# A change to a kernel

A Trainium2 kernel in raw Bass. Each change is traced through the code before it is run; then its result is given, and at the end why.

## The kernel

This version passes the check below. Parts that the changes do not touch are left out, as marked.

~~~python
from contextlib import ExitStack
import concourse.bass as bass
from concourse import mybir
ALU = mybir.AluOpType
ACT = mybir.ActivationFunctionType
F32 = mybir.dt.float32
F16 = mybir.dt.float16
BF16 = mybir.dt.bfloat16
U32 = mybir.dt.uint32
AX_X = mybir.AxisListType.X
ds = bass.ds
P = 128
EPS = 1e-5
WS = 8.0
PBIAS = 6.931471805599453
def build(nc, L0_attn_x, L0_attn_W, L0_ffn_Wr, L0_ffn_br, L0_ffn_ln_g, L0_ffn_ln_b, L0_ffn_W1, L0_ffn_b1,
          L0_ffn_W2, L0_ffn_b2, L1_attn_wq, L1_attn_wk, L1_attn_wv, L1_attn_wo, L1_ffn_router_w,
          L1_ffn_router_b, L1_ffn_w1, L1_ffn_b1, L1_ffn_w2, L1_ffn_b2, out):
    B, S, D = L0_attn_x.shape
    NT = B * S // P
    TB = 4
    N = TB * P
    NB = NT // TB
    JT = S // P
    E0, _, F0 = L0_ffn_W1.shape
    E1, _, F1 = L1_ffn_w1.shape
    SCORE = 1.0 / float((D / 16) ** 0.5)
    assert D == P and NB == 2 * B and JT == 2 * TB and E0 * F0 == E1 * F1 and E0 == JT
    G = 2
    GT = NT // G
    GB = GT // TB
    QG = -(-(GT + E0 - 1) // TB)
    ST = QG * TB
    QUADS = G * QG
    NI0 = F0 // P
    NI1 = F1 // P
# ... lines 37 to 42 left out
    with ExitStack() as ctx:
        def sb(name, shape, dt=F32):
            return ctx.enter_context(nc.sbuf_tensor(name, shape, dt))
        def sem(name):
            return ctx.enter_context(nc.semaphore(name))
        ps = ctx.enter_context(nc.psum_tensor("ps", [P, 8, N], F32))
        x = sb("x", [P, NT, D])
        xT_hi = sb("xT_hi", [P, NT * P], F16)
        xT_lo = sb("xT_lo", [P, NT * P], F16)
# ... lines 52 to 61 left out
        b2 = sb("b2", [E1, D])
# ... lines 63 to 74 left out
        stage_b = sb("stage_b", [P, EF])
        pw_raw = sb("pw_raw", [P, 4, D])
        pw_hi = sb("pw_hi", [P, 4, D], F16)
        pw_lo = sb("pw_lo", [P, 4, D], F16)
        held = sb("held", [P, 1])
        mv = sb("mv", [P, NT, 2])
        sd = sb("sd", [P, NT])
        r0 = sb("r0", [P, NT])
        nt1 = sb("nt1", [P, NT])
        nt2 = sb("nt2", [P, NT])
# ... lines 85 to 90 stand in the diff
        agg8 = sb("agg8", [P, JT, 2])
        st8 = sb("st8", [P, JT, 6])
        xn = sb("xn", [P, JT, P])
# ... lines 94 to 115 left out
        pos = sb("pos", [P, NT], U32)
        tex = sb("tex", [P, G * ST], mybir.dt.int32)
        gate = sb("gate", [P, NT])
# ... lines 119 to 126 left out
        xT32 = sb("xT32", [P, 2, N])
# ... lines 128 to 142 left out
        cT = xT32
# ... lines 144 to 147 left out
        q_hi, q_lo, k_hi, k_lo = (qk[:, n * S:(n + 1) * S] for n in range(4))
# ... lines 149 to 163 left out
        yg = h_parts[:].rearrange("p a q c n -> p (a q c n)").bitcast(F32).rearrange("p (t d) -> p t d", d=D)
# ... lines 165 to 176 left out
        in_x = [sem(f"in_x{b}") for b in range(B)]
# ... lines 178 to 185 left out
        n1 = sem("n1")
        n2 = sem("n2")
        a_t = sem("a_t")
# ... lines 189 to 194 left out
        r_exp = sem("r_exp")
        oh_done = sem("oh_done")
        pre_mm = sem("pre_mm")
# ... lines 198 to 204 stand in the diff
        xg_done = sem("xg_done")
        xghi_done = sem("xghi_done")
        xglo_done = sem("xglo_done")
# ... lines 208 to 211 left out
        s2_mm = sem("s2_mm")
        y_low = sem("y_low")
        y_cp = sem("y_cp")
        yadd = sem("yadd")
# ... lines 216 to 221 left out
        x2_in = sem("x2_in")
        y_out = sem("y_out")
        pool_const = sem("pool_const")
        pool_zero = sem("pool_zero")
        consts = sem("consts")
# ... lines 227 to 232 stand in the diff
        sqrt_done = sem("sqrt_done")
        normed = sem("normed")
        transposed = sem("transposed")
        hi_made = sem("hi_made")
        t32_made = sem("t32_made")
        lo_made = sem("lo_made")
# ... lines 239 to 245 left out
        routed_mm = sem("routed_mm")
# ... lines 247 to 252 left out
        b2_added = sem("b2_added")
        ew_hi = sem("ew_hi")
        ew_lo = sem("ew_lo")
# ... lines 256 to 263 left out
        acc_done = sem("acc_done")
# ... lines 265 to 269 left out
        qk_lo = sem("qk_lo")
# ... lines 271 to 275 left out
        p_exp = sem("p_exp")
        p_hi_even = sem("p_hi_even")
# ... lines 278 to 289 left out
        x3_done = sem("x3_done")
        x_in = L0_attn_x.rearrange("b (j p) d -> b p j d", p=P)
        x2_nat = x2_dram.rearrange("b (j p) d -> b p j d", p=P)
        x2_per = x2_dram.rearrange("b (e j) d -> b e (j d)", j=JT)
# ... lines 294 to 299 stand in the diff
        PAIRS = QUADS // 2
        @block.sync
        def _(sp):
            for b in range(B):
                sp.dma_start(x[:, JT * b:JT * (b + 1), :], x_in[b]).then_inc(in_x[b], 16)
                if b == 0:
                    sp.dma_start(W_raw[:], L0_attn_W).then_inc(in_W, 16)
            for dst, src in (
# ... lines 308 to 311 left out
                    (b2[:], L1_ffn_b2),
                    (ln_g[:], L0_ffn_ln_g.rearrange("(p a) -> p a", a=1)),
                    (ln_b[:], L0_ffn_ln_b.rearrange("(p a) -> p a", a=1))):
                sp.dma_start(dst, src).then_inc(in_small, 16)
            sp.wait_ge(rows_zero, 1)
            for row in (0, ROW_LO):
                sp.dma_start(b1_raw[row:row + E0], L0_ffn_b1).then_inc(in_rows, 16)
                sp.dma_start(b2_raw[row:row + E0], L0_ffn_b2).then_inc(in_rows, 16)
            sp.dma_start(stage_a[:].rearrange("p (e f) -> p e f", e=E0), L0_ffn_W1.rearrange("e d f -> d e f")).then_inc(in_w1, 16)
            sp.dma_start(stage_b[:].rearrange("p (e f) -> p e f", e=E0),
                         L0_ffn_W2.rearrange("e (p c) d -> p e (c d)", p=P)).then_inc(in_w2, 16)
            sp.wait_ge(zeroed, 4)
            for g in range(G):
                for k in range(ST // JT):
                    sp.dma_start(xs_dram[g].rearrange("(k p r) d -> k p (r d)", p=P, r=JT)[k], zeros).then_inc(zinit, 16)
            for n, w in enumerate((L1_attn_wq, L1_attn_wk, L1_attn_wv, L1_attn_wo)):
                sp.dma_start(pw_raw[:, n, :], w).then_inc(in_pw, 16)
            for q in range(QUADS + 2):
                if q < QUADS:
                    g, k = q // QG, q % QG
                    if k == 0:
                        sp.wait_ge(scattered[g], 16 * GT)
                    if q >= 2:
                        sp.wait_ge(xs_tr, q - 1)
                    sp.dma_start(xs_t[:, q % 2], xs_dram[g][k * N:(k + 1) * N, :].rearrange("(t p) d -> p t d", p=P)).then_inc(in_xs[q % 2], 16)
                if q == 2:
                    sp.wait_ge(ew_lo, 2)
                    sp.dma_start(stage_a[:].rearrange("p (e f) -> p e f", e=E1), L1_ffn_w1.rearrange("e d f -> d e f")).then_inc(in_w1, 16)
                    sp.dma_start(stage_b[:].rearrange("p (e f) -> p e f", e=E1),
                                 L1_ffn_w2.rearrange("e (p c) d -> p e (c d)", p=P)).then_inc(in_w2, 16)
                if q >= 2:
                    g, k = (q - 2) // QG, (q - 2) % QG
# ... lines 344 to 360 stand in the diff
            nc.gpsimd.memset(ident[:], 0.0).then_inc(pool_zero, 1)
            nc.gpsimd.memset(tri_bf[:], 1.0).then_inc(pool_zero, 1)
            nc.gpsimd.memset(notfirst[:], 1.0).then_inc(pool_zero, 1)
            nc.gpsimd.memset(qk_room[:], 0.0).then_inc(rows_zero, 1)
            nc.gpsimd.iota(iota_i[:], [[1, E1]], channel_multiplier=0).then_inc(pool_zero, 1)
# ... lines 366 to 387 left out
            pool.wait_ge(zinit, 16 * G * (ST // JT))
            for g in range(G):
                pool.wait_ge(pos_done, g + 1)
                for t in range(g * GT, (g + 1) * GT):
                    nc.gpsimd.indirect_dma_start(xs_dram[g], bass.IndirectOffsetOnAxis(pos[:, t:t + 1], 0), xn_tile(t),
                                                 None).then_inc(scattered[g], 16)
            for g in range(G):
                for par in range(2):
# ... lines 396 to 402 stand in the diff
                                    w1_hi[:].rearrange("d (e c p) -> d e c p", e=E1, c=NI1), ALU.subtract).then_inc(ew_lo, 1)
            nc.gpsimd.tensor_tensor(w2_lo[:, W2_AT:], raw_w2, w2_hi[:, W2_AT:], ALU.subtract).then_inc(ew_lo, 1)
            nc.gpsimd.tensor_tensor(w2_lo[:, 0:W2_AT], raw_w2[:, EF // P - W2_AT:], w2_hi[:, 0:W2_AT],
                                    ALU.subtract).then_inc(ew_lo, 1)
            def probabilities(b):
                for v in range(1, 2 * JT, 2):
                    pool.wait_ge(p_hi_odd, b * JT + v // 2 + 1)
                    nc.gpsimd.tensor_tensor(pr_lo[:, v // JT, v % JT, :], prob32[v % 4], pr_hi[:, v // JT, v % JT, :],
                                            ALU.subtract).then_inc(p_lo_odd, 1)
            probabilities(0)
            with pool.Fori(1, B) as b:
                probabilities(b)
            def low_parts(f):
                for q in range(QS):
                    s = f * QS + q
                    pool.wait_ge(hhi_odd, s + 1)
                    if not (isinstance(f, int) and s < QS):
                        pool.wait_ge(g2_done, s - QS + 1)
                    nc.gpsimd.tensor_tensor(h_lo[:, q, 1, :], h32[:, (q % 2) * 2 + 1, :], h_hi[:, q, 1, :],
                                            ALU.subtract).then_inc(hlo_odd, 1)
# ... lines 423 to 426 left out
        def _(act):
            act.wait_ge(pool_const, POOL_CONSTS)
            act.wait_ge(in_W, 16)
# ... lines 430 to 439 stand in the diff
                    act.wait_ge(hg_done, j + 1)
                    after(act, scanned, j - 1)
                    hidden, gates_in = ps[:, 4 + 2 * h, :], ps[:, 5 + 2 * h, :]
                    nc.scalar.activation(wA[:, h, :], gates_in, ACT.Sigmoid, scale=-1.0 / WS)
                    nc.scalar.activation(wB[:, h, :], gates_in, ACT.Sigmoid, scale=1.0 / WS)
# ... lines 445 to 453 stand in the diff
            deviations(ve[:], everything)
            for i in range(NB):
                act.wait_ge(p_t, i + 1)
                after(act, rt_mm, i - 1)
                nc.scalar.copy(xT32[:, i % 2, :], ps[:, i % 2, :]).then_inc(p_t32, 1)
            for g in range(G):
                act.wait_ge(shifted, g + 1)
                nc.scalar.activation(ex0[:], exm0[:], ACT.Exp).then_inc(r_exp, 1)
            def features(q, par):
                act.wait_ge(xs_tr, q + 1)
                after(act, xglo_done, q - 1)
                nc.scalar.activation(xg[:, par, :], ps[:, par, :], ACT.Identity, scale=ln_g[:], bias=ln_b[:]).then_inc(xg_done, 1)
                act.wait_ge(xg_done, q + 1)
                after(act, s1_mm, (q - 1) * TB)
                nc.scalar.copy(xg_hi[:, par], xg[:, par, :]).then_inc(xghi_done, 1)
# ... lines 469 to 476 left out
            def split_first(n, E, NI):
                w1v = stage_a[:].rearrange("d (e p c) -> d e c p", e=E, c=NI)
                act.wait_ge(in_w1, 16 * (n + 1))
                nc.scalar.mul(w1_hi[:].rearrange("d (e c p) -> d e c p", e=E, c=NI), w1v, WS).then_inc(ew_hi, 1)
                act.wait_ge(in_w2, 16 * (n + 1))
                nc.scalar.mul(w2_hi[:, W2_AT:], raw_w2, WS).then_inc(ew_hi, 1)
                if n == 1:
                    nc.scalar.mul(w2_hi[:, 0:W2_AT], raw_w2[:, EF // P - W2_AT:], WS).then_inc(ew_hi, 1)
            split_first(0, E0, NI0)
            act.wait_ge(in_rows, 64)
            nc.scalar.mul(b1_rowsv, b1_rawv, WS).then_inc(rows_hi, 1)
            nc.scalar.mul(b2_rows[:], b2_raw, WS * WS).then_inc(rows_hi, 1)
# ... lines 489 to 496 left out
            def experts():
                def steps(f):
                    for q in range(QS):
                        s = f * QS + q
                        for ic in range(NI1):
                            slot = (q % 2) * 2 + ic
                            act.wait_ge(g1_done, s * NI1 + ic + 1)
                            if not (isinstance(f, int) and s < 2):
                                act.wait_ge((hlo_done, hlo_odd)[ic], s - 1)
                            e = (f % (E1 // QS)) * QS + q
                            nc.scalar.activation(h32[:, slot, :], ps[:, slot, :], ACT.Gelu, scale=1.0 / WS,
                                                 bias=b1[:, ds(e, 1), ic]).then_inc(act_done, 1)
                        act.wait_ge(act_done, s * NI1 + 1)
                        if not (isinstance(f, int) and s < QS):
                            act.wait_ge(g2_done, s - QS + 1)
                        nc.scalar.copy(h_hi[:, q, 0, :], h32[:, (q % 2) * 2, :]).then_inc(hhi_done, 1)
                steps(0)
                with act.Fori(1, STEPS // QS) as f:
# ... lines 515 to 532 stand in the diff
            def queries_keys(b):
                for m in range(4):
                    act.wait_ge(qk_mm, b * 4 + m + 1)
# ... lines 536 to 542 stand in the diff
                for qt in range(JT):
                    act.wait_ge(o_rcp, b * JT + qt + 1)
                    nc.scalar.activation(o32[:, qt, :], ps[:, 6 + qt % 2, 0:D], ACT.Identity,
                                         scale=osum[:, qt:qt + 1]).then_inc(o_norm, 1)
                act.wait_ge(o_norm, b * JT + JT)
                after(act, wo_mm, b)
                nc.scalar.copy(o_hi, o32[:]).then_inc(o_hi_done, 1)
            def probabilities(b):
                for u in range(2 * JT + 1):
                    if u < 2 * JT:
                        act.wait_ge(st_mm, b * 2 * JT + u + 1)
                        after(act, (p_lo_even, p_lo_odd)[u % 2], b * JT + u // 2 - 1)
                        nc.scalar.activation(prob32[u % 4], ps[:, u % 4, :], ACT.Exp, bias=pbias_c[:]).then_inc(p_exp, 1)
                    if u % 2 == 1:
                        v = u - 1
                        act.wait_ge(p_exp, b * 2 * JT + v + 1)
                        if v == 0:
                            after(act, pv_mm, b * JT)
                        nc.scalar.copy(pr_hi[:, v // JT, v % JT, :], prob32[v % 4]).then_inc(p_hi_even, 1)
                    if u in (7, 9):
                        hc = (u - 7) // 2
                        act.wait_ge(vp_mm, b * 2 + hc + 1)
# ... lines 565 to 570 stand in the diff
                normalised(b - 1)
                probabilities(b)
# ... lines 573 to 583 stand in the diff
                    after(act, b2_mm, i - 1)
                    nc.scalar.copy(cT[0:E1, i % 2, :], ps[0:E1, 6 + i % 2, :]).then_inc(cT_cp, 1)
            for g in range(G):
# ... lines 587 to 590 left out
            transposed_weights(G - 1)
            experts()
        @block.vector
        def _(dve):
            dve.wait_ge(W_hi_done, 1)
            nc.vector.scalar_tensor_tensor(out=W_lo[:], in0=W_raw[:], scalar=WS, in1=W_hi[:], op0=ALU.mult,
                                           op1=ALU.subtract).then_inc(W_split, 1)
            def wait_alone(semaphore, value):
                dve.wait_ge(semaphore, value)
                nc.vector.memset(held[:], 0.0)
            def split_experts():
# ... lines 602 to 608 left out
                ins.then_inc(ew_lo, 1)
                nc.vector.scalar_tensor_tensor(out=w2_lo[:, W2_AT:], in0=raw_w2, scalar=WS, in1=w2_hi[:, W2_AT:],
                                               op0=ALU.mult, op1=ALU.subtract).then_inc(ew_lo, 1)
# ... lines 612 to 616 left out
            TT, TS, STT = nc.vector.tensor_tensor, nc.vector.tensor_scalar, nc.vector.scalar_tensor_tensor
            def token_statistics(b):
                for t in range(JT):
                    ins = nc.vector.bn_stats(st8[:, t, :], x[:, b * JT + t, :])
                link(ins)
                for t in range(JT):
                    ins = nc.vector.bn_aggr(mv[:, b * JT + t, :], st8[:, t, :])
                counted[0] += 1
                ins.then_inc(mv_ready, 1)
                dve.wait_ge(mv_ready, counted[0])
            def inverse_root(res, variance, cols, n):
                dve.wait_ge(sqrt_done, n)
                link(nc.vector.reciprocal(r0[:, cols], sd[:, cols]))
                link(TT(nt1[:, cols], r0[:, cols], r0[:, cols], ALU.mult))
# ... lines 631 to 636 stand in the diff
            for b in range(B):
# ... lines 638 to 644 stand in the diff
                    link(TT(wC[:, h, :], wC[:, h, :], wD[:, h, :], ALU.max))
                    link(TT(wB[:, h, :], wB[:, h, :], wC[:, h, :], ALU.mult))
                    after(dve, back_t, i - 1)
                    nc.vector.tensor_tensor_scan(hT[:, h, :], wA[:, h, :], wB[:, h, :], 0.0 if h == 0 else hT[:, 0, N - 1:N],
                                                 ALU.mult, ALU.add).then_inc(scanned, 1)
                    dve.wait_ge(scanned, i + 1)
                j = i + 2
                if 0 <= j < NB:
# ... lines 653 to 664 stand in the diff
                    xb = x[:, j * TB:(j + 1) * TB, :].rearrange("p t d -> p (t d)")
                    TT(xb, ps[:, 2 + j % 2, :], xb, ALU.add).then_inc(x_added, 1)
                    dve.wait_ge(x_added, j + 1)
                    if j % 2 == 1:
                        token_statistics(j // 2)
            inverse_root(rs, mv[:, :, 1], everything, 2)
            link(TT(nt1[:], rs[:], rs[:], ALU.mult))
            TT(ve[:], mv[:, :, 1], nt1[:], ALU.mult).then_inc(ve_ready, 1)
            inverse_root(rs2, ve[:], everything, 3)
            link(STT(out=unscale[:], in0=ve[:], scalar=EPS, in1=rs2[:], op0=ALU.add, op1=ALU.mult))
            link(TT(rs[:], rs[:], rs2[:], ALU.mult))
            dve.wait_ge(a_t, NB)
            for i in range(NB):
                for t in range(i * TB, (i + 1) * TB):
                    ins = normal(xn_tile(t), t, rs)
# ... lines 680 to 682 left out
            def route(g):
                tiles = slice(g * GT, (g + 1) * GT)
                dve.wait_ge(rt_mm, GB * (g + 1))
# ... lines 686 to 689 left out
                TT(exm0[:], lg0[:], over(top0[:], GT, E0), ALU.subtract).then_inc(shifted, 1)
# ... lines 691 to 694 left out
                TT(oh_bf[:], iob, over(first0[:], GT, E0), ALU.is_equal).then_inc(oh_done, 1)
# ... lines 696 to 700 left out
            def sort_positions(g):
# ... lines 702 to 718 left out
                nc.vector.tensor_copy(pos[:, g * GT:(g + 1) * GT], posf[:]).then_inc(pos_done, 1)
                link(TT(big[:].rearrange("p e j -> p j e"), ends[:].unsqueeze(1).to_broadcast([P, ST, E0]),
                        jf[:].unsqueeze(2).to_broadcast([P, ST, E0]), ALU.is_le))
                tiles = slice(g * ST, (g + 1) * ST)
                link(nc.vector.tensor_reduce(texf[:, tiles], big[:].rearrange("p e j -> p j e"), AX_X, ALU.add))
                link(TS(texf[:, tiles], texf[:, tiles], float(E0 - 1), None, ALU.min))
                nc.vector.tensor_copy(tex[:, tiles], texf[:, tiles]).then_inc(tex_done, 1)
# ... lines 726 to 735 left out
            STT(out=b1_rowsv[low], in0=b1_rawv[low], scalar=WS, in1=b1_rowsv[low], op0=ALU.mult,
                op1=ALU.subtract).then_inc(rows_lo, 1)
            STT(out=b2_rows[low], in0=b2_raw[low], scalar=WS * WS, in1=b2_rows[low], op0=ALU.mult,
                op1=ALU.subtract).then_inc(rows_lo, 1)
            def features(q, par):
                dve.wait_ge(xghi_done, q + 1)
                TT(xg_lo[:, par], xg[:, par, :], xg_hi[:, par], ALU.subtract).then_inc(xglo_done, 1)
# ... lines 743 to 745 left out
            def output(q, par, pair):
                dve.wait_ge(s2_mm, q * TB + 2 * pair + 2)
# ... lines 748 to 753 left out
                TT(low, y[:, :, 0], low, ALU.add).then_inc(y_cp, 1)
            def quad(q, par, next_features=True):
                for t in range(TB):
                    if t % 2 == 0 and not (isinstance(q, int) and q == 0):
# ... lines 758 to 761 left out
                    STT(out=s_lo[:, t].rearrange("p c n -> p (c n)"), in0=ps[:, 2 + t, :], scalar=0.0,
                        in1=s_hi[:, t].rearrange("p c n -> p (c n)"), op0=ALU.max, op1=ALU.subtract).then_inc(slo_done, 1)
            dve.wait_ge(tex_done, G)
# ... lines 765 to 768 left out
                for par in range(2):
                    quad(p * 2 + par, par)
            quad(QUADS - 2, 0)
# ... lines 772 to 800 stand in the diff
                        in1=pw_hi[:].rearrange("p n d -> p (n d)"), op0=ALU.mult, op1=ALU.subtract).then_inc(pw_lo_done, 1)
            def experts():
                def accumulate(s, q):
                    dve.wait_ge(g2_done, s + 1)
                    if not (isinstance(s, int) and s == 0):
                        dve.wait_ge(acc_done, s)
                    for t in range(TB):
                        tile = (s // E1) * TB + t
                        xt = x[:, ds(tile, 1), :].rearrange("p a d -> p (a d)")
                        ins = nc.vector.scalar_tensor_tensor(out=xt, in0=ps[:, 4 + q, t * P:(t + 1) * P],
                                                             scalar=comb[:, ds(s * TB + t, 1)], in1=xt,
                                                             op0=ALU.mult, op1=ALU.add)
                    ins.then_inc(acc_done, 1)
                def steps(f):
                    for q in range(QS):
                        s = f * QS + q
                        dve.wait_ge(act_done, s * NI1 + 2)
                        if not (isinstance(f, int) and s < QS):
# ... lines 819 to 821 left out
                        nc.vector.tensor_tensor(h_lo[:, q, 0, :], h32[:, (q % 2) * 2, :], h_hi[:, q, 0, :],
                                                ALU.subtract).then_inc(hlo_done, 1)
                        if not (isinstance(f, int) and s < LAG):
                            accumulate(s - LAG, q % 2)
                steps(0)
                with dve.Fori(1, STEPS // QS) as f:
                    steps(f)
# ... lines 829 to 842 stand in the diff
                    after(dve, st_mm, b * 2 * JT)
                if values:
                    after(dve, o_norm, (b - 1) * JT)
                for qt in range(JT):
                    if scores:
# ... lines 848 to 854 left out
                    if scores:
                        dve.wait_ge(max_done, b * JT + qt + 1)
                        TS(dg[:, qt, :], ident[:], nmax[:, qt:qt + 1], -1.0, ALU.mult, ALU.mult).then_inc(diag_done, 1)
                if values:
                    dve.wait_ge(o_hi_done, b)
                    TT(o_lo, o32[:], o_hi, ALU.subtract).then_inc(o_lo_done, 1)
            def residual(b):
# ... lines 862 to 882 stand in the diff
                    dve.wait_ge(p_exp, b * 2 * JT + v + 2)
                    nc.vector.tensor_copy(pr_hi[:, v // JT, v % JT + 1, :], prob32[(v + 1) % 4]).then_inc(p_hi_odd, 1)
                    dve.wait_ge(p_hi_even, b * JT + v // 2 + 1)
                    TT(pr_lo[:, v // JT, v % JT, :], prob32[v % 4], pr_hi[:, v // JT, v % JT, :],
                       ALU.subtract).then_inc(p_lo_even, 1)
                    if v == 6 and previous:
                        residual(b - 1)
                    if v in (8, 10):
                        hc = (v - 8) // 2
                        dve.wait_ge(vp_hi, b * 2 + hc + 1)
# ... lines 893 to 913 stand in the diff
                link(TT(lg, raw, br[1][:].unsqueeze(1).to_broadcast([P, GT, E1]), ALU.add))
                for t in range(GT):
# ... lines 916 to 920 left out
                TT(exm, lg, over(top[:, :, 0], GT, E1), ALU.subtract).then_inc(shifted1, 1)
                link(nc.vector.tensor_copy(idf[:], idx[:]))
                iob = iota_e[:].unsqueeze(1).to_broadcast([P, GT, E1])
                for k in range(4):
                    ins = TT(eqk[:, k], iob, over(idf[:, :, k], GT, E1), ALU.is_equal)
                link(ins)
                link(TT(eqk[:, 0:2], eqk[:, 0:2], eqk[:, 2:4], ALU.add))
                link(TT(eqk[:, 0], eqk[:, 0], eqk[:, 1], ALU.add))
                dve.wait_ge(exp_done, g + 1)
                link(TT(num, ex, eqk[:, 0], ALU.mult))
                link(nc.vector.tensor_reduce(den[:], num, AX_X, ALU.add))
                link(nc.vector.reciprocal(rden[:], den[:]))
                TT(cw[:, g], num, over(rden[:], GT, E1), ALU.mult).then_inc(c_ready, 1)
                dve.wait_ge(c_ready, g + 1)
                for k in range(GB):
                    i = g * GB + k
                    cv = comb[:, i * E1 * TB:(i + 1) * E1 * TB].rearrange("p (e t) -> p t e", t=TB)
# ... lines 938 to 948 stand in the diff
        def _(pe):
            mm = nc.tensor.matmul
            def product(out, a, b, last=True):
                mm(out, a[0], b[0], start=True, stop=False)
                mm(out, a[0], b[1], start=False, stop=False)
                return mm(out, a[1], b[0], start=False, stop=last)
# ... lines 955 to 960 left out
            for i in range(-3, NB):
# ... lines 962 to 966 left out
                if 0 <= j < NB:
# ... lines 968 to 972 left out
                    product(ps[:, bank + 1, :], (W_hi[:, D:2 * D], W_lo[:, D:2 * D]), xi).then_inc(hg_done, 1)
                j = i + 3
                if j < NB:
                    pe.wait_ge(n1, j + 1)
# ... lines 977 to 979 left out
            pe.wait_ge(x_added, NB)
# ... lines 981 to 993 left out
            for g in range(G):
# ... lines 995 to 997 left out
                mm(ps[:, 2 + g, 256:256 + GT * E0], ones_bf[:], oh, start=True, stop=True).then_inc(pre_mm, 1)
            def turned(q, par):
                pe.wait_ge(in_xs[par], 16 * (q // 2 + 1) if isinstance(q, int) else (q - par) * 8 + 16)
# ... lines 1001 to 1018 left out
            def output(q, t, par, expert):
# ... lines 1020 to 1030 left out
                ins.then_inc(s2_mm, 1)
# ... lines 1032 to 1045 left out
            pe.wait_ge(tex_done, G)
            pe.wait_ge(ew_lo, 2)
# ... lines 1048 to 1057 left out
            def turned_block(i, k):
                pe.wait_ge(normed, k * NB + i + 1)
                if i >= 4:
                    pe.wait_ge(lo_made, k * NB + i - 3)
                turn([xh[:, i % 2, t, :] for t in range(TB)], i % 4, transposed)
            def experts():
                def first(f, q):
                    s = f * QS + q
                    blk = f // (E1 // QS)
                    e = (f % (E1 // QS)) * QS + q
                    xi = (xT_hi[:, ds(blk * N, N)], xT_lo[:, ds(blk * N, N)])
                    for ic in range(NI1):
                        if not (isinstance(f, int) and s < 2):
                            pe.wait_ge(act_done, s * NI1 + ic - 3)
                        w = ds((e * NI1 + ic) * P, P)
                        product(ps[:, (q % 2) * 2 + ic, :], (w1_hi[:, w], w1_lo[:, w]), xi).then_inc(g1_done, 1)
                def second(f, q):
                    s = f * QS + q - LAG
                    e = (f % (E1 // QS)) * QS + q
# ... lines 1077 to 1083 stand in the diff
                        o = ps[:, 4 + q % 2, tok]
                        for ic in range(NI1):
                            both = w2_parts[:, ds(e * NI1 + ic, 1)].rearrange("p a h n -> p (a h n)")
                            mm(o, h_hi[:, buf, ic, tok], both[:, 0:P], start=ic == 0, stop=False)
# ... lines 1088 to 1094 stand in the diff
                        second(0, q)
                with pe.Fori(1, STEPS // QS) as f:
                    for q in range(QS):
                        first(f, q)
# ... lines 1099 to 1102 left out
            pe.wait_ge(y_cp, QUADS * 2)
# ... lines 1104 to 1106 left out
            for i in range(NB):
                turned_block(i, 0)
            pe.wait_ge(pw_lo_done, 1)
            pe.wait_ge(lo_made, NB)
            def queries_keys(b):
                for m in range(4):
# ... lines 1113 to 1121 stand in the diff
                    pe.wait_ge(qk_hi, b * 4 + 4)
                    after(pe, p_exp, b * 2 * JT)
                if values:
# ... lines 1125 to 1131 stand in the diff
                            pe.wait_ge(max_done, b * JT + qt - 1)
                        for h in range(2):
                            ins = mm(ps[:, 2 * (qt % 2) + h, :], q_hi[:, qt * P:(qt + 1) * P], k_hi[:, h * N:(h + 1) * N],
                                     start=True, stop=True)
                        ins.then_inc(sn_mm, 1)
                    if values:
# ... lines 1138 to 1141 left out
                        for kt in range(JT):
                            ph, pl = pr_hi[:, qh, kt, t * P:(t + 1) * P], pr_lo[:, qh, kt, t * P:(t + 1) * P]
                            mm(o, ph, v_hi[:, kt, :], start=kt == 0, stop=False)
                            mm(o, ph, v_lo[:, kt, :], start=False, stop=False)
# ... lines 1146 to 1153 left out
            def shifted_scores(b, previous=True):
                pe.wait_ge(diag_done, b * JT + JT)
                pe.wait_ge(qk_lo, b * 4 + 4)
                for u in range(2 * JT):
# ... lines 1158 to 1167 left out
                    if u in (5, 7):
                        hc = (u - 5) // 2
                        for t in range(TB):
                            cols = ds(b * S + (hc * TB + t) * P, P)
# ... lines 1172 to 1183 left out
            pe.wait_ge(x3_done, B)
            for i in range(NB + 1):
# ... lines 1186 to 1188 left out
                if j >= 0:
                    pe.wait_ge(t32_made, j + 1)
                    for t in range(TB):
                        k = (j % GB) * TB + t
                        ins = mm(ps[:, 4 + j // GB, k * E1:(k + 1) * E1], xT32[:, j % 2, t * P:(t + 1) * P], Wr[1][:],
                                 start=True, stop=True)
                    ins.then_inc(routed_mm, 1)
            pe.wait_ge(lo_made, 2 * NB)
            for i in range(NB + 1):
                if i < NB:
                    g = i // GB
                    pe.wait_ge(c_ready, g + 1)
                    after(pe, cT_cp, i - 1)
                    for t in range(TB):
                        ins = nc.tensor.transpose(ps[0:E1, 6 + i % 2, t * P:(t + 1) * P], cw[:, g, (i % GB) * TB + t, :], ident[:])
                    ins.then_inc(cT_mm, 1)
# ... lines 1205 to 1213 stand in the diff
_INS = ["L0_attn_x", "L0_attn_W", "L0_ffn_Wr", "L0_ffn_br", "L0_ffn_ln_g", "L0_ffn_ln_b", "L0_ffn_W1", "L0_ffn_b1",
        "L0_ffn_W2", "L0_ffn_b2", "L1_attn_wq", "L1_attn_wk", "L1_attn_wv", "L1_attn_wo", "L1_ffn_router_w",
        "L1_ffn_router_b", "L1_ffn_w1", "L1_ffn_b1", "L1_ffn_w2", "L1_ffn_b2"]
# ... lines 1217 to 1234 left out
~~~

## The check

Each version is built for the chip and then run in the instruction-level simulator with its race detector on. The run must end, and the outputs must be finite and agree with the reference within bounds. A version can fail by a data race, a semaphore race, a deadlock, NaN or inf, wrong values, a read of memory that it has not written, or a refusal by the build. The simulator fills memory that was never written with NaN and refuses most reads of bytes that still belong to an earlier tile.

## Change 1, to the kernel above

~~~diff
--- before.py
+++ after.py
@@ -85,6 +85,7 @@
         nt3 = sb("nt3", [P, NT])
         rs = sb("rs", [P, NT])
         rs2 = sb("rs2", [P, NT])
+        nmr = sb("nmr", [P, NT])
         ve = sb("ve", [P, NT])
         unscale = sb("unscale", [P, NT])
         xh = sb("xh", [P, 2, TB, P])
@@ -198,7 +199,7 @@
         pos_done = sem("pos_done")
         tex_done = sem("tex_done")
         scattered = [sem(f"scattered{g}") for g in range(G)]
-        gath = [sem(f"gath{g}") for g in range(G)]
+        gath = [sem(f"gath{b}") for b in range(B)]
         in_xs = [sem("in_xs0"), sem("in_xs1")]
         y_st = [sem("y_st0"), sem("y_st1")]
         xs_tr = sem("xs_tr")
@@ -227,6 +228,7 @@
         W_split = sem("W_split")
         W_hi_done = sem("W_hi_done")
         mv_ready = sem("mv_ready")
+        scale_ready = sem("scale_ready")
         stats = sem("stats")
         aggr = sem("aggr")
         mv_copied = sem("mv_copied")
@@ -294,6 +296,8 @@
         out_per = out.rearrange("b (e j) d -> b e (j d)", j=JT)
         block = ctx.enter_context(nc.Block())
         POOL_CONSTS = 12
+        def b2_bank(i):
+            return i if i < GB else 4 + i % 2
         def after(engine, semaphore, count):
             if not (isinstance(count, int) and count <= 0):
                 engine.wait_ge(semaphore, count)
@@ -344,17 +348,18 @@
                     sp.wait_ge(y_cp, 2 * (q - 1))
                     sp.dma_start(ys_dram[g][k * N:(k + 1) * N, :].rearrange("(t p) d -> p t d", p=P),
                                  ysb[:, q % 2, :].rearrange("p (t d) -> p t d", t=TB)).then_inc(y_st[q % 2], 16)
-            sp.wait_ge(yadd, G)
+            sp.wait_ge(yadd, B)
             for b in range(B):
                 sp.dma_start(x2_nat[b], x[:, JT * b:JT * (b + 1), :]).then_inc(x2_out, 16)
             sp.wait_ge(x2_out, 16 * B)
             sp.wait_ge(ew_lo, 5)
             for b in range(B):
                 sp.dma_start(stage_a[:, b * S:(b + 1) * S], x2_per[b]).then_inc(x2_in, 16)
-            sp.wait_ge(acc_done, NB * E1)
-            for b in range(B):
-                sp.dma_start(out_per[b], x[:, JT * b:JT * (b + 1), :].rearrange("p j d -> p (j d)")).then_inc(y_out, 16)
-            sp.wait_ge(y_out, 16 * B)
+            for i in range(NB):
+                sp.wait_ge(acc_done, (i + 1) * E1)
+                sp.dma_start(out_per[i // 2][:, (i % 2) * N:(i % 2 + 1) * N],
+                             x[:, TB * i:TB * (i + 1), :].rearrange("p j d -> p (j d)")).then_inc(y_out, 16)
+            sp.wait_ge(y_out, 16 * NB)
         @block.gpsimd
         def _(pool):
             I32 = mybir.dt.int32
@@ -396,7 +401,7 @@
                     pool.wait_ge(y_st[par], 16 * (QG // 2) * (g + 1))
                 for t in range(g * GT, (g + 1) * GT):
                     nc.gpsimd.indirect_dma_start(yg[:, t, :], None, ys_dram[g],
-                                                 bass.IndirectOffsetOnAxis(pos[:, t:t + 1], 0)).then_inc(gath[g], 16)
+                                                 bass.IndirectOffsetOnAxis(pos[:, t:t + 1], 0)).then_inc(gath[t // JT], 16)
             pool.wait_ge(ew_scaled, 2)
             nc.gpsimd.tensor_tensor(w1_lo[:].rearrange("d (e c p) -> d e c p", e=E1, c=NI1),
                                     stage_a[:].rearrange("d (e p c) -> d e c p", e=E1, c=NI1),
@@ -430,10 +435,17 @@
             nc.scalar.mul(W_hi[:], W_raw[:], WS).then_inc(W_hi_done, 1)
             def deviations(variance, cols):
                 nc.scalar.activation(sd[:, cols], variance, ACT.Sqrt, bias=eps_c[:]).then_inc(sqrt_done, 1)
+            def normals(i, n):
+                act.wait_ge(scale_ready, n)
+                for t in range(TB):
+                    tile = i * TB + t
+                    ins = nc.scalar.activation(xh[:, i % 2, t, :], x[:, tile, :], ACT.Identity, bias=nmr[:, tile:tile + 1],
+                                               scale=rs[:, tile:tile + 1])
+                return ins
             everything = slice(0, NT)
             act.wait_ge(mv_ready, B)
             deviations(mv[:, :, 1], everything)
-            for i in range(-3, NB):
+            for i in range(-4, NB):
                 j = i + 1
                 if 0 <= j < NB:
                     h = j % 2
@@ -445,9 +457,13 @@
                     nc.scalar.activation(wC[:, h, :], hidden, ACT.Sigmoid, scale=1.0 / WS)
                     nc.scalar.activation(wD[:, h, :], hidden, ACT.Identity, scale=1.0 / WS, bias=half[:]).then_inc(gates, 1)
                 j = i + 3
-                if j < NB:
+                if 0 <= j < NB:
                     act.wait_ge(a_t, j + 1)
                     nc.scalar.copy(xT_hi[:, j * N:(j + 1) * N], ps[:, j % 2, :]).then_inc(a_hi, 1)
+                j = i + 4
+                if j < NB:
+                    after(act, a_t, j - 1)
+                    normals(j, 1).then_inc(n1, 1)
             act.wait_ge(mv_ready, 2 * B)
             deviations(mv[:, :, 1], everything)
             act.wait_ge(ve_ready, 1)
@@ -515,18 +531,26 @@
                     steps(f)
             act.wait_ge(pw_t, 1)
             nc.scalar.mul(pw_hi[:].rearrange("p n d -> p (n d)"), ps[:, 7, :], WS).then_inc(pw_hi_done, 1)
-            act.wait_ge(mv_ready, 2 * B + B // G)
-            deviations(mv[:, 0:GT, 1], slice(0, GT))
-            act.wait_ge(s2_mm, QUADS * TB)
-            split_first(1, E1, NI1)
+            def features_of(first, last, k, n):
+                for i in range(first, last + 1):
+                    if i < last:
+                        after(act, transposed, k * NB + i - 1 if i >= 2 else 0)
+                        normals(i, n).then_inc(normed, 1)
+                    j = i - 1
+                    if j >= first:
+                        act.wait_ge(transposed, k * NB + j + 1)
+                        if k == 1:
+                            after(act, routed_mm, j - 1)
+                            nc.scalar.copy(xT32[:, j % 2, :], ps[:, j % 4, :]).then_inc(t32_made, 1)
+                        nc.scalar.copy(xT_hi[:, j * N:(j + 1) * N], ps[:, j % 4, :]).then_inc(hi_made, 1)
             for g in range(G):
-                if g > 0:
-                    act.wait_ge(mv_ready, 2 * B + (g + 1) * (B // G))
-                    deviations(mv[:, g * GT:(g + 1) * GT, 1], slice(g * GT, (g + 1) * GT))
-                for i in range(g * GB, (g + 1) * GB):
-                    act.wait_ge(transposed, i + 1)
-                    nc.scalar.copy(xT_hi[:, i * N:(i + 1) * N], ps[:, i % 4, :]).then_inc(hi_made, 1)
+                tiles = slice(g * GT, (g + 1) * GT)
+                act.wait_ge(mv_ready, 2 * B + (g + 1) * (B // G))
+                deviations(mv[:, tiles, 1], tiles)
+                features_of(g * GB, (g + 1) * GB, 0, g + 2)
                 if g == 0:
+                    act.wait_ge(s2_mm, QUADS * TB)
+                    split_first(1, E1, NI1)
                     act.wait_ge(ew_hi, 5)
                     nc.scalar.mul(stage_a[:], stage_a[:], WS).then_inc(ew_scaled, 1)
                     nc.scalar.mul(stage_b[:], stage_b[:], WS).then_inc(ew_scaled, 1)
@@ -536,7 +560,7 @@
                     hc = m % 2
                     if m == 0:
                         after(act, st_mm, b * 2 * JT)
-                    nc.scalar.mul((q_hi if m < 2 else k_hi)[:, hc * N:(hc + 1) * N], ps[:, 4 + hc, :],
+                    nc.scalar.mul((q_hi if m < 2 else k_hi)[:, hc * N:(hc + 1) * N], ps[:, 4 + m, :],
                                   SCORE / WS if m < 2 else 1.0 / WS).then_inc(qk_hi, 1)
             def normalised(b):
                 after(act, o_lo_done, b)
@@ -565,6 +589,7 @@
                         nc.scalar.mul(v_hi[:, hc * TB:(hc + 1) * TB, 0:D], ps[:, 4 + hc, :].rearrange("p (t d) -> p t d", t=TB),
                                       1.0 / WS).then_inc(vp_hi, 1)
             queries_keys(0)
+            act.wait_ge(ew_lo, 5)
             probabilities(0)
             with act.Fori(1, B) as b:
                 queries_keys(b)
@@ -573,11 +598,7 @@
             normalised(B - 1)
             act.wait_ge(mv_copied, B)
             deviations(mv[:, :, 1], everything)
-            for i in range(NB):
-                act.wait_ge(transposed, NB + i + 1)
-                after(act, routed_mm, i - 1)
-                nc.scalar.copy(xT32[:, i % 2, :], ps[:, i % 4, :]).then_inc(t32_made, 1)
-                nc.scalar.copy(xT_hi[:, i * N:(i + 1) * N], ps[:, i % 4, :]).then_inc(hi_made, 1)
+            features_of(0, NB, 1, 4)
             def transposed_weights(g):
                 for i in range(g * GB, (g + 1) * GB):
                     act.wait_ge(cT_mm, i + 1)
@@ -631,6 +652,9 @@
                 link(STT(out=nt2[:, cols], in0=variance, scalar=EPS, in1=nt1[:, cols], op0=ALU.add, op1=ALU.mult))
                 link(TS(nt3[:, cols], nt2[:, cols], -0.5, 1.5, ALU.mult, ALU.add))
                 link(TT(res[:, cols], r0[:, cols], nt3[:, cols], ALU.mult))
+            def shift(cols):
+                STT(out=nmr[:, cols], in0=mv[:, cols, 0], scalar=-1.0, in1=rs[:, cols], op0=ALU.mult,
+                    op1=ALU.mult).then_inc(scale_ready, 1)
             everything = slice(0, NT)
             def normal(dst, t, scale):
                 return TS(dst, x[:, t, :], mv[:, t, 0:1], scale[:, t:t + 1], ALU.subtract, ALU.mult)
@@ -638,7 +662,8 @@
                 dve.wait_ge(in_x[b], 16)
                 token_statistics(b)
             inverse_root(rs, mv[:, :, 1], everything, 1)
-            for i in range(-3, NB + 1):
+            shift(everything)
+            for i in range(-2, NB + 1):
                 if 0 <= i < NB:
                     h = i % 2
                     dve.wait_ge(gates, i + 1)
@@ -653,12 +678,6 @@
                     cols = slice(j * N, (j + 1) * N)
                     dve.wait_ge(a_hi, j + 1)
                     TT(xT_lo[:, cols], ps[:, j % 2, :], xT_hi[:, cols], ALU.subtract).then_inc(a_lo, 1)
-                j = i + 3
-                if j < NB:
-                    after(dve, a_t, j - 1)
-                    for t in range(TB):
-                        ins = normal(xh[:, j % 2, t, :], j * TB + t, rs)
-                    ins.then_inc(n1, 1)
                 j = i - 1
                 if j >= 0:
                     dve.wait_ge(back_t, j + 1)
@@ -772,29 +791,23 @@
             quad(QUADS - 1, 1, next_features=False)
             for pair in range(2):
                 output(QUADS - 1, 1, pair)
-            def features_of(first, last, k):
-                for i in range(first, last + 2):
-                    if i < last:
-                        if i >= 2:
-                            dve.wait_ge(transposed, k * NB + i - 1)
-                        for t in range(TB):
-                            ins = normal(xh[:, i % 2, t, :], i * TB + t, rs)
-                        ins.then_inc(normed, 1)
-                    j = i - 2
-                    if j >= first:
-                        dve.wait_ge(hi_made, k * NB + j + 1)
-                        cols = slice(j * N, (j + 1) * N)
-                        TT(xT_lo[:, cols], ps[:, j % 4, :], xT_hi[:, cols], ALU.subtract).then_inc(lo_made, 1)
+            def low_features(first, last, k):
+                for i in range(first, last):
+                    dve.wait_ge(hi_made, k * NB + i + 1)
+                    cols = slice(i * N, (i + 1) * N)
+                    TT(xT_lo[:, cols], ps[:, i % 4, :], xT_hi[:, cols], ALU.subtract).then_inc(lo_made, 1)
             for g in range(G):
-                dve.wait_ge(gath[g], 16 * GT)
-                for t in range(g * GT, (g + 1) * GT):
-                    ins = STT(out=x[:, t, :], in0=yg[:, t, :], scalar=gate[:, t:t + 1], in1=x[:, t, :], op0=ALU.mult, op1=ALU.add)
-                ins.then_inc(yadd, 1)
-                dve.wait_ge(yadd, g + 1)
                 for b in range(g * B // G, (g + 1) * B // G):
+                    dve.wait_ge(gath[b], 16 * JT)
+                    for t in range(b * JT, (b + 1) * JT):
+                        ins = STT(out=x[:, t, :], in0=yg[:, t, :], scalar=gate[:, t:t + 1], in1=x[:, t, :], op0=ALU.mult, op1=ALU.add)
+                    ins.then_inc(yadd, 1)
+                    dve.wait_ge(yadd, b + 1)
                     token_statistics(b)
-                inverse_root(rs, mv[:, g * GT:(g + 1) * GT, 1], slice(g * GT, (g + 1) * GT), g + 4)
-                features_of(g * GB, (g + 1) * GB, 0)
+                tiles = slice(g * GT, (g + 1) * GT)
+                inverse_root(rs, mv[:, tiles, 1], tiles, g + 4)
+                shift(tiles)
+                low_features(g * GB, (g + 1) * GB, 0)
                 if g == 0:
                     dve.wait_ge(pw_hi_done, 1)
                     STT(out=pw_lo[:].rearrange("p n d -> p (n d)"), in0=ps[:, 7, :], scalar=WS,
@@ -829,14 +842,13 @@
                 for s in range(STEPS - LAG, STEPS):
                     accumulate(s, s % 2)
                 dve.wait_ge(acc_done, STEPS)
-            dve.wait_ge(x2_in, 16 * B)
             dve.wait_ge(v_const, 3)
             def queries_keys(b):
                 for m in range(4):
                     dve.wait_ge(qk_hi, b * 4 + m + 1)
                     cols = slice((m % 2) * N, (m % 2 + 1) * N)
                     hi, lo = (q_hi, q_lo) if m < 2 else (k_hi, k_lo)
-                    STT(out=lo[:, cols], in0=ps[:, 4 + m % 2, :], scalar=SCORE / WS if m < 2 else 1.0 / WS, in1=hi[:, cols],
+                    STT(out=lo[:, cols], in0=ps[:, 4 + m, :], scalar=SCORE / WS if m < 2 else 1.0 / WS, in1=hi[:, cols],
                         op0=ALU.mult, op1=ALU.subtract).then_inc(qk_lo, 1)
             def maxima(b, scores=True, values=True):
                 if scores:
@@ -862,21 +874,20 @@
                 dve.wait_ge(wo_mm, b + 1)
                 STT(out=x[:, ds(b * JT, JT), :].rearrange("p j d -> p (j d)"), in0=ps[:, 6:8, :].rearrange("p a n -> p (a n)"),
                     scalar=1.0 / WS, in1=stage_a[:, ds(b * S, S)], op0=ALU.mult, op1=ALU.add).then_inc(x3_done, 1)
-            def batch_statistics(b):
-                if not isinstance(b, int):
+            def batch_statistics(b, tiles):
+                if tiles.start == 0:
                     wait_alone(x3_done, b + 1)
-                else:
-                    dve.wait_ge(x3_done, b + 1)
-                for t in range(JT):
+                for t in range(JT)[tiles]:
                     ins = nc.vector.bn_stats(st8[:, t, :], x[:, ds(b * JT + t, 1), :].rearrange("p a d -> p (a d)"))
-                ins.then_inc(stats, 1)
-                dve.wait_ge(mv_copied, b)
-                wait_alone(stats, b + 1)
-                for t in range(JT):
-                    ins = nc.vector.bn_aggr(agg8[:, t, :], st8[:, t, :])
-                ins.then_inc(aggr, 1)
-                dve.wait_ge(aggr, b + 1)
-                nc.vector.tensor_copy(mv[:, ds(b * JT, JT), :], agg8[:]).then_inc(mv_copied, 1)
+                if tiles.stop == JT:
+                    ins.then_inc(stats, 1)
+                    dve.wait_ge(mv_copied, b)
+                    wait_alone(stats, b + 1)
+                    for t in range(JT):
+                        ins = nc.vector.bn_aggr(agg8[:, t, :], st8[:, t, :])
+                    ins.then_inc(aggr, 1)
+                    dve.wait_ge(aggr, b + 1)
+                    nc.vector.tensor_copy(mv[:, ds(b * JT, JT), :], agg8[:]).then_inc(mv_copied, 1)
             def probabilities(b, previous=True):
                 after(dve, pv_mm, b * JT)
                 for v in range(0, 2 * JT, 2):
@@ -893,21 +904,23 @@
                         tiles = slice(hc * TB, (hc + 1) * TB)
                         STT(out=v_lo[:, tiles, 0:D], in0=ps[:, 4 + hc, :].rearrange("p (t d) -> p t d", t=TB), scalar=1.0 / WS,
                             in1=v_hi[:, tiles, 0:D], op0=ALU.mult, op1=ALU.subtract).then_inc(vp_lo, 1)
-                if previous:
-                    batch_statistics(b - 1)
+                    if v >= JT and previous:
+                        batch_statistics(b - 1, slice(v - JT, v - JT + 2))
             queries_keys(0)
             maxima(0, values=False)
+            dve.wait_ge(ew_lo, 5)
             probabilities(0, previous=False)
+            dve.wait_ge(x2_in, 16 * B)
             with dve.Fori(1, B) as b:
                 queries_keys(b)
                 maxima(b)
                 probabilities(b)
             maxima(B, scores=False)
             residual(B - 1)
-            batch_statistics(B - 1)
+            batch_statistics(B - 1, slice(0, JT))
             dve.wait_ge(mv_copied, B)
             inverse_root(rs, mv[:, :, 1], everything, G + 4)
-            features_of(0, NB, 1)
+            shift(everything)
             def route_top(g):
                 dve.wait_ge(routed_mm, GB * (g + 1))
                 raw = ps[:, 4 + g, 0:GT * E1].rearrange("p (t e) -> p t e", t=GT)
@@ -938,11 +951,12 @@
                     ins = TS(cv, cw[:, g, k * TB:(k + 1) * TB, :], 1.0 / WS, None, ALU.mult)
                 link(ins)
             for g in range(G):
+                low_features(g * GB, (g + 1) * GB, 1)
                 route_top(g)
             for i in range(NB):
                 dve.wait_ge(b2_mm, i + 1)
                 xb = x[:, i * TB:(i + 1) * TB, :].rearrange("p t d -> p (t d)")
-                TT(xb, ps[:, i % 4, :], xb, ALU.add).then_inc(b2_added, 1)
+                TT(xb, ps[:, b2_bank(i), :], xb, ALU.add).then_inc(b2_added, 1)
             dve.wait_ge(b2_added, NB)
             experts()
         @block.tensor
@@ -1077,7 +1091,9 @@
                     buf = (q - LAG) % QS
                     pe.wait_ge(hlo_done, s + 1)
                     pe.wait_ge(hlo_odd, s + 1)
-                    if not (isinstance(s, int) and s < 2):
+                    if isinstance(s, int) and s < 2:
+                        pe.wait_ge(b2_added, NB)
+                    else:
                         pe.wait_ge(acc_done, s - 1)
                     for t in range(TB):
                         tok = slice(t * P, (t + 1) * P)
@@ -1088,7 +1104,7 @@
                             mm(o, h_hi[:, buf, ic, tok], both[:, P:2 * P], start=False, stop=False)
                             ins = mm(o, h_lo[:, buf, ic, tok], both[:, 0:P], start=False, stop=ic == NI1 - 1)
                     ins.then_inc(g2_done, 1)
-                pe.wait_ge(b2_added, NB)
+                pe.wait_ge(b2_added, GB)
                 for q in range(QS):
                     first(0, q)
                     if q >= LAG:
@@ -1113,9 +1129,9 @@
                     if m < 2:
                         after(pe, vp_lo, b * 2)
                     else:
-                        pe.wait_ge(qk_lo, b * 4 + m - 1)
+                        after(pe, x3_done, b - 1)
                     cols, w = ds(b * S + (m % 2) * N, N), m // 2
-                    product(ps[:, 4 + m % 2, :], (pw_hi[:, w, :], pw_lo[:, w, :]),
+                    product(ps[:, 4 + m, :], (pw_hi[:, w, :], pw_lo[:, w, :]),
                             (xT_hi[:, cols], xT_lo[:, cols])).then_inc(qk_mm, 1)
             def scores_and_values(b, scores=True, values=True):
                 if scores:
@@ -1125,7 +1141,10 @@
                     pe.wait_ge(p_lo_even, b * JT)
                     pe.wait_ge(p_lo_odd, b * JT)
                     pe.wait_ge(vp_lo, b * 2)
-                    after(pe, x3_done, b - 1)
+                    if scores:
+                        pe.wait_ge(qk_lo, b * 4 + 4)
+                    else:
+                        pe.wait_ge(x3_done, b - 1)
                 for qt in range(JT):
                     if scores:
                         if qt >= 2:
@@ -1205,9 +1224,10 @@
                 j = i - 1
                 if j >= 0:
                     pe.wait_ge(cT_cp, j + 1)
-                    after(pe, b2_added, j - 3)
+                    if j >= GB + 2:
+                        pe.wait_ge(b2_added, j - 1)
                     for t in range(TB):
-                        ins = mm(ps[:, j % 4, t * P:(t + 1) * P], cT[0:E1, j % 2, t * P:(t + 1) * P], b2[:], start=True, stop=True)
+                        ins = mm(ps[:, b2_bank(j), t * P:(t + 1) * P], cT[0:E1, j % 2, t * P:(t + 1) * P], b2[:], start=True, stop=True)
                     ins.then_inc(b2_mm, 1)
             pe.wait_ge(ew_lo, 5)
             experts()
~~~

### Trace

1. Diff in order.
 - New SBUF `nmr` [P,NT], `gath` now per batch, new semaphore `scale_ready`, helper `b2_bank`.
 - SP: `yadd` count B; output in NB half-batch DMAs gated by `acc_done`.
 - Pool: gathers increment `gath[t // JT]`.
 - ACT: `normals` writes `xh` in both phases; loop starts at -4; `features_of` merges normals with copies of bank j%4; `split_first(1)` moved later; q/k banks become 4+m; new `ew_lo` wait.
 - DVE: `shift`, per-batch gather adds, `low_features`, `x2_in` wait moved, `batch_statistics` in slices, `route_top` interleaved, b2 banks.
 - PE: `b2_added` waits, q/k banks and `x3_done`/`qk_lo` waits, b2 banks.

2. `nmr` has one writer, `STT(out=nmr..., scalar=-1.0, in1=rs) ... scale_ready`. It gives -mean*rs, so Identity(rs*x + nmr) equals (x-mean)*rs. Signals: everything 1, g=0 2, g=1 3, last 4. ACT waits 1, g+2 = 2 and 3, then 4. These agree. `rs` comes from a `link`ed op, and the [P,1] scale and bias are legal ACTIVATE operands. `nmr` costs NT*4 bytes per partition, which is small.

3. First phase on ACT. i=-4: normals(0), n1=1. i=-3: `act.wait_ge(a_t, 1)`, copy block 0, then normals(1). i=-2: copy block 1, then `after(act, a_t, 1)` and normals(2) into `xh[0]`, whose block-0 transposes are finished. Does PE starve? Its `n1 >= j+1` at iteration j-3 is met at ACT iteration j-4, which waits `hg_done` j-2 and `a_t` j, both from earlier PE iterations. At the end, i=NB-4 would give normals at j=NB-4+4, excluded; NB-5 gives block NB-1. No cycle shows.

4. Does ACT read x, rs or nmr while DVE replaces them? The add to block j waits `back_t`, which follows `hg_done`, transposes and `n1` of j. The rs rewrite follows every such add. mv is rewritten in the loop, but ACT normals do not read mv; the chain through `back_t` is the ordering.

5. i=0 and 1 have no `transposed` wait, yet ACT already waited `mv_ready` 2B+B/G, which follows the layer-0 experts, so both `xh` slots are free. For i>=2 it waits `transposed` i-1, freeing block i-2. With k=1 the first two are covered by ACT's own `transposed` NB in k=0. PE bank reuse: `pe.wait_ge(lo_made, k * NB + i - 3)` covers block i-4, whose hi copy precedes its lo read.

6. `split_first(1)` now follows features of g=0. Can `xT_hi` be written before the layer-0 experts end? ACT waits `mv_ready` 2B+B/G, and DVE reaches that only after `output(QUADS - 1, 1, pair)`, which waits `s2_mm` up to QUADS*TB. That closes it. ew_hi, ew_scaled and then Pool's three ew_lo still follow in order, and Pool's gathers need none of them.

7. Gathers: each batch has JT DMAs of 16, and DVE waits the full total 16*JT on that batch's semaphore. `st8` reuse is held by the `mv_ready` wait inside `token_statistics`. SP's `yadd` B matches B increments.

8. The `x2_in` wait left the start of attention. What did it guard? `stage_a` is read in `residual`, first inside the Fori after the new wait. It also implied ew_lo 5, now explicit on ACT and DVE before `probabilities(0)`. `queries_keys(0)` and `maxima(0)` run before it on DVE, writing q_lo, k_lo and dg. `qk` is one tensor that ACT already wrote without that wait; the placement of dg is in omitted lines. x itself is rewritten only by residual, after `x2_out` through `x2_in`.

9. q/k banks 4..7. Batch b, m<2 waits `vp_lo` 2b, so the v reads of banks 4,5 are done. m>=2 waits `x3_done` b-1: wo of batch b-2 in banks 6,7 has been read by residual(b-2). Batch b-1's k in 6,7 was read by then too, because `shifted_scores` waits qk_lo. Values for b-1 then write 6,7 after `qk_lo` 4b+4. The final call without scores waits `x3_done` B-1. DVE's `queries_keys(b)` needs only qk_hi, so no cycle forms. Bank 7's weight transposes end at `pw_lo_done`.

10. Sliced statistics: v=8,10,12,14 give tiles 0-2, 2-4, 4-6, 6-8. Residual at v=6 comes first, and `x3_done` is awaited at slice 0. The `aggr` wait of the previous batch protects `st8`.

11. k=1 with `route_top(0)` between the two halves of `low_features`. That routine waits `exp_done` 1, which ACT gives only after `features_of(0, NB, 1, 4)` has all NB blocks. PE's block NB-1 needs lo_made NB+NB-4, while DVE has supplied NB+GB. This requires NB-4 <= GB, and since NB=2*GB, GB <= 4. At GB=4: need NB+4, have NB+4, so it runs; at GB=8 it would deadlock. The shape is not printed. `b2_bank(i) = i if i < GB else 4 + i % 2` only makes sense for GB <= 4, since banks 6,7 hold the cT transposes. routed_mm GB needs only block GB's transpose, which needs lo_made NB+GB-3. No stall at that size.

12. b2 banks: the writes to banks 0..GB-1 follow `lo_made` 2*NB. Banks 4,5 are written for j>=GB only after `cT_cp`, hence c_ready 2, after both raw routing reads. j>=GB+2 waits b2_added j-1, which is block j-2. Experts' `first` writes banks 0..3 after b2_added GB; `second` takes banks 4,5 after b2_added NB at s=0.

13. Output: acc_done (i+1)*E1 marks the last step of block i, since tile = (s//E1)*TB+t and DVE waits acc_done in sequence. Columns (i%2)*512 take four tiles of 128. y_out totals 16*NB.

14. No fault follows from the printed lines. The riskiest place is the single-count margin in step 11, closed by `lo_made, k * NB + i - 3` at GB=4; the next is scratch aliasing in omitted lines during the newly overlapped routing. The forecast is a pass.

Verdict before the run: it passes the check (chance of passing: 77 in 100).

### Result

The version passed the check.

## Why change 1 passed

A near version failed with a data race:

~~~text
RaceCondition: Single-core race (core 0)
WRITE(stage_b) without proper synchronization with prior op READ(stage_b) which is Pool instruction #95, but this WRITE is only synchronized with Pool instructions through #29.
Prior Instruction I-392 :  PL TensorTensor out=[dt.float16@w2_parts_set+1152:[[9216, 128], [256, 32], [1, 128]]] in=[dt.float32@stage_b_set:[[4096, 128], [1, 4096]], dt.float16@w2_parts_set+1024:[[9216, 128], [256, 32], [1, 128]]] op=AluOpType.subtract  update:S[ew_lo]++1
Current Instruction I-883 : ACT TensorCopy wait:S[p_exp]>=1 out=[dt.float16@stage_b_set:[[8192, 128], [1, 512]]] in=[dt.float32@wA_set:[[1024, 128], [1, 512]]]  update:S[p_hi_even]++1
~~~

From that version to this one:

~~~diff
--- before.py
+++ after.py
@@ -590,4 +590,5 @@
                                       1.0 / WS).then_inc(vp_hi, 1)
             queries_keys(0)
+            act.wait_ge(ew_lo, 5)
             probabilities(0)
             with act.Fori(1, B) as b:
@@ -908,4 +909,5 @@
             queries_keys(0)
             maxima(0, values=False)
+            dve.wait_ge(ew_lo, 5)
             probabilities(0, previous=False)
             dve.wait_ge(x2_in, 16 * B)
~~~

The fragile place is the start of attention. The message shows ACT's `p_hi_even` copy, the `pr_hi` write in `probabilities`, landing in `stage_b`. Pool instruction #95, a `w2_lo` subtract that posts `ew_lo`, still reads `stage_b`.

In the passing kernel the order came through another engine. DVE began with `dve.wait_ge(x2_in, 16 * B)`, and SP starts those loads only after `sp.wait_ge(ew_lo, 5)`. ACT's first exponential waits on `st_mm`, which PE issues after `diag_done`, a DVE signal. So ACT inherited the order.

This change moves the `x2_in` wait behind `probabilities(0)`, which cuts that chain. The near version has the move without the two new waits, and there ACT's write is "only synchronized with Pool instructions through #29".

`act.wait_ge(ew_lo, 5)` restores the order: two increments for layer 0 and three from Pool for layer 1 make 5, so it passes only after Pool's last subtract. It cannot deadlock, because ACT posts both `ew_scaled` earlier.

The message names only ACT. DVE's `pr_hi` copies wait on `p_exp`, which ACT posts after its wait, so ACT's line alone likely suffices (not run). The deciding rule is the code's `ew_lo` count together with the message; the overlay's definition is not printed.

On a chip. No chip run of this version is shown, and a pass in the simulator leaves that open.

The trace in hindsight. Step 8 decided it: the moved wait "also implied ew_lo 5, now explicit on ACT and DVE before `probabilities(0)`". It did not say which bytes needed it, namely `pr_hi` in `stage_b`, and it did not follow ACT's old protection through `st_mm` and `diag_done`. Step 14 therefore named a different place as the riskiest.

Step 11 rested on a guess that GB is 4 or less. The pass excludes the deadlock for the tested shape. Step 8 left `dg` and step 14 left routing scratch to omitted lines; the pass reports no race on either in the simulator.

To carry over. When a wait is moved later, list every order it carried, including those that reached other engines through its signals, and check each overlaid buffer whose first write now comes before the wait.
